# A change to a kernel

A Trainium2 kernel in Tile for eight cores. Each change is traced through the code before it is run; then its result is given, and at the end why.

## The inputs

From the reference program:

~~~python
kernel_name = 'mk_seq_postln_d1_jaxref_r4_5dc73c'
_drawn_inputs = setup_float32
def setup_float32(seed: int=0):
    np.random.seed(seed)
    _w = jnp.asarray
    def _L0_attn_setup():
        import jax, jax.numpy as jnp
        import numpy as np
        B, L, D = (8, 1024, 256)
        key = jax.random.key(0)
        k1, k2, k3, k4, k5 = jax.random.split(key, 5)
        s = 1.0 / np.sqrt(D)
        return {'x': jax.random.normal(k1, (B, L, D), dtype=jnp.float32), 'Wg': jax.random.uniform(k2, (1, D), dtype=jnp.float32, minval=-s, maxval=s), 'bg': jax.random.uniform(k3, (1,), dtype=jnp.float32, minval=-s, maxval=s), 'Wout': jax.random.uniform(k4, (D, D), dtype=jnp.float32, minval=-s, maxval=s), 'bout': jax.random.uniform(k5, (D,), dtype=jnp.float32, minval=-s, maxval=s)}
    _L0_attn_in = _L0_attn_setup()
    def _L0_ffn_setup():
        import jax, jax.numpy as jnp
        import numpy as np
        DIM = 256
        def _reference_tuple_inner(x, W_r, W_k, W_v, mu_r, mu_k):
            B, T, C = x.shape
            x_prev = jnp.concatenate([jnp.zeros((B, 1, C), x.dtype), x[:, :-1, :]], axis=1)
            xr = mu_r * x + (1.0 - mu_r) * x_prev
            xk = mu_k * x + (1.0 - mu_k) * x_prev
            r = jax.nn.sigmoid(jnp.einsum('btc,dc->btd', xr, W_r))
            k = jnp.einsum('btc,dc->btd', xk, W_k)
            k_act = jnp.square(jax.nn.relu(k))
            out = r * jnp.einsum('btc,dc->btd', k_act, W_v)
            new_state = x[:, -1, :]
            return (out, new_state)
        key = jax.random.key(0)
        ks = jax.random.split(key, 6)
        B, T, C = (8, 512, DIM)
        x = jax.random.normal(ks[0], (B, T, C), dtype=jnp.float32)
        s = 1.0 / np.sqrt(C)
        W_r = jax.random.uniform(ks[1], (C, C), jnp.float32, -s, s)
        W_k = jax.random.uniform(ks[2], (C, C), jnp.float32, -s, s)
        W_v = jax.random.uniform(ks[3], (C, C), jnp.float32, -s, s)
        mu_r = jax.random.uniform(ks[4], (C,), jnp.float32)
        mu_k = jax.random.uniform(ks[5], (C,), jnp.float32)
        return {'x': x, 'W_r': W_r, 'W_k': W_k, 'W_v': W_v, 'mu_r': mu_r, 'mu_k': mu_k}
    _L0_ffn_in = _L0_ffn_setup()
    _d = {'L0_attn_x': _L0_attn_in['x'], 'L0_attn_Wg': _L0_attn_in['Wg'], 'L0_attn_bg': _L0_attn_in['bg'], 'L0_attn_Wout': _L0_attn_in['Wout'], 'L0_attn_bout': _L0_attn_in['bout'], 'L0_ffn_W_r': _L0_ffn_in['W_r'], 'L0_ffn_W_k': _L0_ffn_in['W_k'], 'L0_ffn_W_v': _L0_ffn_in['W_v'], 'L0_ffn_mu_r': _L0_ffn_in['mu_r'], 'L0_ffn_mu_k': _L0_ffn_in['mu_k']}
    _x0 = _d['L0_attn_x']
    _d['L0_attn_x'] = jax.random.normal(jax.random.fold_in(jax.random.key(0), 1), (2, 2048, 256), dtype=_x0.dtype)
    del _x0
    return _d
def setup_float32(seed=0):
    import zlib
    import numpy as np
    out = dict(_drawn_inputs(seed))
    spreads = {}
    factors = {'L0_ffn_W_r': 3.084, 'L0_ffn_mu_r': 6.452}
    for name, (base, spread) in spreads.items():
        noise = np.random.default_rng([zlib.crc32(name.encode()), seed]).standard_normal(out[name].shape)
        drawn = base * np.exp(spread * noise) if base else spread * noise
        out[name] = jnp.asarray(drawn.astype(out[name].dtype))
    for name, factor in factors.items():
        out[name] = (out[name] * factor).astype(out[name].dtype)
    return out
def setup_inputs():
    return {k: jnp.asarray(v).astype(jnp.bfloat16) for k, v in setup_float32(0).items()}
~~~

## The kernel

This version passes the check below.

~~~python
from contextlib import ExitStack
from concourse import bass, mybir
from concourse.libnrt import (
    PhysicalAddress,
    get_dma_mask_from_physical,
    logical_to_physical_core_id,
)
from concourse.masks import make_identity
BF = mybir.dt.bfloat16
F32 = mybir.dt.float32
ACT = mybir.ActivationFunctionType
OP = mybir.AluOpType
POOL = mybir.EngineType.Pool
SP = mybir.EngineType.SP
NODE = 128
P = 128
T = 512
C = 256
NT = 4
EPS = 1e-5
N_WARM = 4
def input_shard_spec():
    return {"L0_attn_x": ("core_a", ("core_b", "hbm"), None)}
def _phys(node_id_4):
    return [logical_to_physical_core_id(lg, node_id_4, trn_type="TRN2") for lg in range(NODE)]
def _mask(src, dst, taken, n):
    free = get_dma_mask_from_physical(src, dst) & ~taken
    es = [e for e in range(16) if free >> e & 1][:n]
    assert len(es) == n
    return sum(1 << e for e in es)
def kernel(tc, ins, outs):
    nc = tc.nc
    x = ins["L0_attn_x"]
    out = outs[0]
    n_arms = NODE if _phys(0) == _phys(1) else 4 * NODE
    H = T // 2
    with ExitStack() as es:
        cst = es.enter_context(tc.sbuf_pool(name="cst", bufs=1))
        sb = es.enter_context(tc.sbuf_pool(name="sb", bufs=1))
        wk = es.enter_context(tc.sbuf_pool(name="wk", bufs=8))
        ps = es.enter_context(tc.psum_pool(name="ps", bufs=1))
        es.enter_context(
            tc.manual_schedule(
                engines={
                    mybir.EngineType.PE,
                    mybir.EngineType.Activation,
                    mybir.EngineType.DVE,
                    mybir.EngineType.Pool,
                }
            )
        )
        def bank(shape, dt, name, at):
            return ps.tile(shape, dt, name=name, tag=at)
        rcvE = sb.tile([7, C], BF, name="rcvE")
        rcvP = sb.tile([6, 2], F32, name="rcvP")
        rcvX = sb.tile([1, C], BF, name="rcvX")
        dumE = sb.tile([1, 6, C], BF, name="dumE")
        dumP = sb.tile([6, 2], F32, name="dumP")
        dumX = sb.tile([1, C], BF, name="dumX")
        gat = [sb.tile([P, 8, C], BF, name=f"gat{j}") for j in range(NT)]
        o = [sb.tile([P, C], BF, name=f"o{j}") for j in range(NT)]
        xn = sb.tile([P, NT, C], BF, name="xn")
        xv = x[0].rearrange("(j p) c -> p j c", p=P)
        for i in range(2):
            nc.sync.dma_start(out=xn[:, 2 * i : 2 * i + 2, :], in_=xv[:, 2 * i : 2 * i + 2, :])
        wg = cst.tile([P, 2], BF, name="wg")
        bg = cst.tile([P, 1], BF, name="bg")
        wnat = {}
        mus = {}
        def load_w(k):
            w = cst.tile([P, 2, C], BF, name="n_" + k)
            nc.sync.dma_start(out=w[:], in_=ins[k].rearrange("(h p) c -> p h c", p=P))
            wnat[k] = w
        def load_mu(k):
            m = cst.tile([P, 2], BF, name="b_" + k)
            nc.sync.dma_start(out=m[:], in_=ins[k].rearrange("(h p) -> p h", p=P))
            mus[k] = m
        load_w("L0_attn_Wout")
        load_w("L0_ffn_W_k")
        load_mu("L0_ffn_mu_k")
        load_mu("L0_ffn_mu_r")
        load_w("L0_ffn_W_r")
        load_w("L0_ffn_W_v")
        warm = cst.tile([P, T], BF, name="warm")
        nc.vector.memset(warm[:], 0.0)
        scr = cst.tile([P, 1], F32, name="scr")
        nc.scalar.activation(scr[:], warm[:, 0:1], ACT.Sigmoid)
        nc.gpsimd.dma_start(out=wg[:], in_=ins["L0_attn_Wg"][0].rearrange("(h p) -> p h", p=P))
        nc.gpsimd.dma_start(out=bg[:], in_=ins["L0_attn_bg"][None, :].broadcast_to([P, 1]))
        imp = cst.tile([P, H], BF, name="imp")
        nc.vector.memset(imp[:, P:H], 0.0)
        make_identity(nc, imp[:, 0:P])
        ident = imp[:, 0:P]
        nc.vector.memset(rcvE[:], 0.0)
        nc.vector.memset(rcvP[:], 1.0)
        nc.vector.memset(rcvX[:], 0.0)
        ones = cst.tile([1, P], BF, name="ones")
        nc.vector.memset(ones[:], 1.0)
        cAc = sb.tile([7, T], BF, name="cAc")
        nc.vector.memset(cAc[:], 1.0)
        mhalf = cst.tile([P, 2], F32, name="mhalf")
        nc.vector.memset(mhalf[:], -0.5)
        wps = bank([P, T], F32, "wps", "w")
        def warm_pe(t, n, w=T):
            for _ in range(n):
                nc.tensor.matmul(t[:, 0:w], warm[:, 0:P], warm[:, 0:w], start=True, stop=True)
        warm_pe(wps, N_WARM)
        with tc.collective(
            replica_groups=[list(range(8))],
            shared_outs=[t[:] for t in (rcvE, rcvP, rcvX, dumE, dumP, dumX, *gat)],
            sems=6 + NT,
        ) as cc:
            semE, semP, semX = cc.sems[0:3]
            semL = cc.sems[3]
            semG = cc.sems[4:]
            def arms(engines):
                for arm in tc.SwitchCoreId(engines, n=n_arms):
                    phys = _phys(arm.node_id_4 & 1)
                    r = arm.logical % 8
                    yield phys, arm.logical - r, r
            def send(phys, src, dst, out_ap, in_ap, sem, mask):
                pa = PhysicalAddress.from_phys(phys[dst])
                cc.remote_dma(
                    out_ap, in_ap, remote_sem=sem, local_sem=semL, pid=pa.pnc, routing_id=pa.rid, dma_engine_mask=mask
                )
            nc.sync.dma_start(out=rcvE[6:7, :], in_=ins["L0_attn_bout"][None, :])
            xT = sb.tile([P, 2, T], BF, name="xT")
            wgb = cst.tile([P, 2, P], BF, name="wgb")
            fbg = cst.tile([P, 2], F32, name="fbg")
            for h in range(2):
                nc.gpsimd.tensor_copy(wgb[:, h, :], wg[:, h : h + 1].broadcast_to([P, P]))
            nc.gpsimd.tensor_scalar(fbg[:, 1:2], bg[:], -1.0, None, OP.mult)
            nc.gpsimd.tensor_copy(fbg[:, 0:1], bg[:])
            for t in range(2):
                for h in range(2):
                    pt = bank([P, H], BF, f"pt{t}{h}", f"y{2 * t + h}")
                    for i in range(2):
                        nc.tensor.transpose(pt[:, i * P : (i + 1) * P], xn[:, 2 * t + i, h * P : (h + 1) * P], ident)
                    cp = nc.scalar.copy if h == 0 else nc.vector.tensor_copy
                    cp(xT[:, h, t * H : (t + 1) * H], pt[:])
            def w_transpose(k, at):
                pt = bank([P, 2, C], BF, "wpt" + k, at)
                for i in range(2):
                    for q in range(2):
                        nc.tensor.transpose(pt[:, i, q * P : (q + 1) * P], wnat[k][:, q, i * P : (i + 1) * P], ident)
                return pt
            wop = w_transpose("L0_attn_Wout", "r0")
            woT = cst.tile([P, 2, C], BF, name="woT")
            nc.vector.tensor_copy(woT[:], wop[:])
            a = sb.tile([P, T], F32, name="a")
            g = sb.tile([P, NT], F32, name="g")
            def gate(t):
                z = bank([P, H], F32, f"z{t}", f"r{1 + t}")
                for h in range(2):
                    nc.tensor.matmul(z[:], wgb[:, h, :], xT[:, h, t * H : (t + 1) * H], start=h == 0, stop=h == 1)
                nc.scalar.activation(a[:, t * H : (t + 1) * H], z[:], ACT.Sigmoid, bias=fbg[:, 1:2], scale=-1.0)
            gate(0)
            zc = bank([P, NT], F32, "zc", "w")
            for j in range(NT):
                for h in range(2):
                    nc.tensor.matmul(
                        zc[:, j : j + 1], xT[:, h, j * P : (j + 1) * P], wg[:, h : h + 1], start=h == 0, stop=h == 1
                    )
            nc.scalar.activation(g[:], zc[:], ACT.Sigmoid, bias=fbg[:, 0:1])
            gate(1)
            A = [sb.tile([P, H if j % 2 == 0 else P], BF, name=f"A{j}") for j in range(NT)]
            for j in range(NT):
                lo = j * P
                n = A[j].shape[1]
                nc.vector.tensor_tensor_scan(A[j][:], a[:, lo : lo + n], imp[:, 0:n], 0.0, OP.mult, OP.add)
            xw = sb.tile([P, NT, C], BF, name="xw")
            for j in range(NT):
                xp = bank([P, C], F32, f"xp{j}", f"r{j}" if j < 3 else "w")
                for h in range(2):
                    nc.tensor.matmul(xp[:], xT[:, h, j * P : (j + 1) * P], woT[:, h, :], start=h == 0, stop=h == 1)
                nc.scalar.mul(xw[:, j, :], xp[:], g[:, j : j + 1])
            y = [bank([P, C], F32, f"y{j}", f"y{j}") for j in range(NT)]
            def acc(j, lhsT, rhs, start=False):
                nc.tensor.matmul(y[j][:], lhsT, rhs, start=start, stop=True, skip_group_check=True)
            def dec(i, j):
                off = (j - i) * P
                return A[i][:, off : off + P]
            sc = sb.tile([1, 2, 6], BF, name="sc")
            nc.gpsimd.tensor_copy(sc[:, 0, :], a[0:1, 0:1].broadcast_to([1, 6]))
            pa = sb.tile([1, 1], F32, name="pa")
            cb = sb.tile([1, 1], F32, name="cb")
            nc.gpsimd.tensor_tensor(pa[:], a[0:1, 0:1], a[0:1, H : H + 1], OP.mult)
            nc.gpsimd.tensor_tensor(
                sc[:, 1, :], pa[:].broadcast_to([1, 6]), A[0][0:1, H - 1 : H].broadcast_to([1, 6]), OP.mult
            )
            m12 = {}
            def mu_split(mk):
                mc = cst.tile([P, 2], F32, name="mc_" + mk)
                md = cst.tile([P, 2], F32, name="md_" + mk)
                nc.gpsimd.tensor_copy(mc[:], mus[mk][:])
                nc.gpsimd.tensor_scalar(md[:], mc[:], -1.0, 1.0, OP.mult, OP.add)
                m12[mk] = (mc, md)
            mu_split("L0_ffn_mu_k")
            nc.gpsimd.tensor_tensor(cb[:], a[0:1, H : H + 1], A[2][0:1, H - 1 : H], OP.mult)
            mu_split("L0_ffn_mu_r")
            def resid(j):
                acc(j, ident, xn[:, j, :], start=True)
            resid(0)
            resid(1)
            acc(0, dec(0, 0), xw[:, 0, :])
            acc(1, dec(0, 1), xw[:, 0, :])
            bc = bank([6, T], F32, "bc", "r1")
            nc.tensor.matmul(bc[:, 0:H], sc[:, 0, :], A[0][0:1, :], start=True, stop=True)
            nc.tensor.matmul(bc[:, H:T], sc[:, 1, :], A[2][0:1, :], start=True, stop=True)
            pp = sb.tile([6, 1], F32, name="pp")
            nc.vector.tensor_copy(pp[:], bc[:, T - 1 : T])
            ewA = bank([1, C], F32, "ewA", "r0")
            nc.tensor.matmul(ewA[:], A[0][:, H - 1 : H], xw[:, 0, :], start=True, stop=False)
            nc.tensor.matmul(ewA[:], A[1][:, P - 1 : P], xw[:, 1, :], start=False, stop=True)
            payEA = sb.tile([1, C], BF, name="payEA")
            nc.vector.tensor_scalar(payEA[:], ewA[:], cb[:], None, OP.mult)
            ew = bank([1, C], F32, "ew", "r2")
            nc.tensor.matmul(ew[:], A[2][:, H - 1 : H], xw[:, 2, :], start=True, stop=False)
            nc.tensor.matmul(ew[:], A[3][:, P - 1 : P], xw[:, 3, :], start=False, stop=True)
            payEB = sb.tile([1, C], BF, name="payEB")
            nc.scalar.copy(payEB[:], ew[:])
            payA = sb.tile([1, C], BF, name="payA")
            nc.scalar.mul(payA[:], ewA[:], a[0:1, H : H + 1])
            acc(1, dec(1, 1), xw[:, 1, :])
            wkp = w_transpose("L0_ffn_W_k", "w")
            resid(2)
            resid(3)
            for j in (2, 3):
                for i in range(2, j + 1):
                    acc(j, dec(i, j), xw[:, i, :])
            wrp = w_transpose("L0_ffn_W_r", "r2")
            for phys, base, r in arms([POOL]):
                s, me = r % 4, base + r
                b4 = base + r - s
                taken = 0
                for d in (1, 2):
                    dst = b4 + (s + d) % 4
                    m = _mask(phys[me], phys[dst], taken, 1)
                    taken |= m
                    tgt = rcvP if s + d < 4 else dumP
                    n = 4 if d == 1 else 2
                    send(phys, me, dst, tgt[6 - n : 6, d - 1 : d], pp[0:n, :], semP, m)
                masks = []
                for d in (1, 2, 3):
                    dst = b4 + (s + d) % 4
                    masks.append(_mask(phys[me], phys[dst], taken, 1))
                    taken |= masks[-1]
                for half, pay in enumerate((payEA, payEB)):
                    for d in (1, 2, 3):
                        row = 2 * (d - 1) + half
                        tgt = rcvE[row : row + 1, :] if s + d < 4 else dumE[0:1, row, :]
                        send(phys, me, b4 + (s + d) % 4, tgt, pay[:], semE, masks[d - 1])
            wk1 = cst.tile([P, 2, C], BF, name="wk1")
            wk2 = cst.tile([P, 2, C], BF, name="wk2")
            wr1 = cst.tile([P, 2, C], BF, name="wr1")
            wr2 = cst.tile([P, 2, C], BF, name="wr2")
            wvT = cst.tile([P, 2, C], BF, name="wvT")
            def evac_k1(i):
                nc.vector.tensor_scalar(wk1[:, i, :], wkp[:, i, :], m12["L0_ffn_mu_k"][0][:, i : i + 1], None, OP.mult)
            evac_k1(0)
            nc.scalar.mul(wk1[:, 1, :], wkp[:, 1, :], m12["L0_ffn_mu_k"][0][:, 1:2])
            for i in range(2):
                nc.scalar.mul(wk2[:, i, :], wkp[:, i, :], m12["L0_ffn_mu_k"][1][:, i : i + 1])
            for m, w in enumerate((wr1, wr2)):
                for i in range(2):
                    nc.scalar.mul(w[:, i, :], wrp[:, i, :], m12["L0_ffn_mu_r"][m][:, i : i + 1])
            cc.wait_inc(semP, 2, acquire=[rcvP[:], dumP[:]])
            for lo in (0, H):
                nc.vector.tensor_scalar(
                    cAc[0:6, lo : lo + H], bc[:, lo : lo + H], rcvP[:, 0:1], rcvP[:, 1:2], OP.mult, OP.mult
                )
            cc.wait_inc(semE, 6, acquire=[rcvE[:], dumE[:]])
            def corr(j):
                acc(j, cAc[:, j * P : (j + 1) * P], rcvE[:])
            corr(0)
            corr(1)
            for j in (2, 3):
                acc(j, A[2][0:1, (j - 2) * P : (j - 1) * P], payA[:])
            corr(2)
            corr(3)
            wvp = w_transpose("L0_ffn_W_v", "w")
            nc.scalar.copy(wvT[:], wvp[:])
            wps2 = bank([P, T], F32, "wps2", "r0")
            warm_pe(wps2, 5)
            x1 = sb.tile([P, NT, C], BF, name="x1")
            x1T = sb.tile([P, 2, T + 2], BF, name="x1T")
            st1 = {}
            def bn1(j):
                st = wk.tile([P, 6], F32, name="st")
                nc.vector.bn_stats(st[:], y[j][:])
                st1[j] = st
            def ag1(j):
                mv = wk.tile([P, 2], F32, name="mv")
                nc.vector.bn_aggr(mv[:], st1[j][:])
                st1[j] = mv
            def ve1(j):
                mv = st1[j]
                ve = wk.tile([P, 1], F32, name="ve")
                rs = wk.tile([P, 1], F32, name="rs")
                nc.vector.tensor_scalar(ve[:], mv[:, 1:2], EPS, None, OP.add)
                nc.gpsimd.tensor_tensor(rs[:], ve[:], mhalf[:, 0:1], OP.pow)
                st1[j] = (mv[:, 0:1], rs[:])
            def norm1(j):
                m, rs = st1[j]
                nc.vector.tensor_scalar(x1[:, j, :], y[j][:], m, rs, OP.subtract, OP.mult)
            pts = {}
            def tr1(j, cp):
                pts[j] = bank([P, 2, P], BF, "x1pt", ("r2", "r0", "r1", "r2")[j])
                for h in range(2):
                    nc.tensor.transpose(pts[j][:, h, :], x1[:, j, h * P : (h + 1) * P], ident)
                if cp is not None:
                    ev1(j, cp)
            def ev1(j, cp):
                cp(x1T[:, :, 2 + j * P : 2 + (j + 1) * P], pts[j][:])
            def send_x():
                for phys, base, r in arms([POOL]):
                    s, me = r % 4, base + r
                    dst = base + r - s + (s + 1) % 4
                    tgt = rcvX if s < 3 else dumX
                    send(phys, me, dst, tgt[:], x1[P - 1 : P, 3, :], semX, _mask(phys[me], phys[dst], 0, 1))
            def halo():
                cc.wait_inc(semX, 1, acquire=[rcvX[:], dumX[:]])
                hp = bank([P, 2], F32, "hp", "r2")
                for h in range(2):
                    nc.tensor.matmul(hp[:, h : h + 1], rcvX[:, h * P : (h + 1) * P], ones[:, 0:1], start=True, stop=True)
                nc.vector.tensor_copy(x1T[:, :, 1:2], hp[:])
            kps, rps, kas, rgs, vps, st2, y2s = {}, {}, {}, {}, {}, {}, {}
            where = {0: ("y1", "w"), 1: ("y0", "r0"), 2: ("y3", "r1"), 3: ("y0", "r0")}
            where_v = {1: "y2", 2: "r2", 3: "y3", 0: "r1"}
            def mm_k(j, parts=(0, 1), kr=(0, 1)):
                srcs = [[x1T[:, h, 2 - p + j * P : 2 - p + (j + 1) * P] for h in range(2)] for p in range(2)]
                if 0 in parts and 0 in kr:
                    kps[j] = bank([P, 2, P], F32, "kp", where[j][0])
                    rps[j] = bank([P, C], F32, "rp", where[j][1])
                def mm(out_, lhsT, rhs, first):
                    nc.tensor.matmul(out_, lhsT, rhs, start=first, stop=True, skip_group_check=True)
                for p in parts if 0 in kr else ():
                    for q in range(2):
                        for h in range(2):
                            w = (wk1, wk2)[p]
                            mm(kps[j][:, q, :], w[:, h, q * P : (q + 1) * P], srcs[p][h], p == 0 and q == 0 and h == 0)
                for p in parts if 1 in kr else ():
                    for h in range(2):
                        mm(rps[j][:], srcs[p][h], (wr1, wr2)[p][:, h, :], p == 0 and h == 0)
            def dve_k(j):
                kr = wk.tile([P, 2, P], BF, name="kr")
                ka = wk.tile([P, 2, P], BF, name="ka")
                nc.scalar.activation(kr[:], kps[j][:], ACT.Relu)
                nc.vector.tensor_tensor(ka[:], kr[:], kr[:], OP.mult)
                kas[j] = ka
            def act_k(j):
                kr = wk.tile([P, 2, P], BF, name="kr")
                ka = wk.tile([P, 2, P], BF, name="ka")
                nc.scalar.activation(kr[:], kps[j][:], ACT.Relu)
                nc.scalar.activation(ka[:], kr[:], ACT.Square)
                kas[j] = ka
            def act_r(j):
                rg = wk.tile([P, C], F32, name="rg")
                nc.scalar.activation(rg[:], rps[j][:], ACT.Sigmoid)
                rgs[j] = rg
            def mm_v(j):
                vp = bank([P, C], F32, "vp", where_v[j])
                for q in range(2):
                    nc.tensor.matmul(vp[:], kas[j][:, q, :], wvT[:, q, :], start=q == 0, stop=q == 1)
                vps[j] = vp
            def dve_y1(j):
                rv = wk.tile([P, C], BF, name="rv")
                nc.vector.tensor_tensor(rv[:], vps[j][:], rgs[j][:], OP.mult)
                y2s[j] = rv
            def dve_add(j):
                y2 = wk.tile([P, C], BF, name="y2")
                nc.vector.tensor_tensor(y2[:], y2s[j][:], x1[:, j, :], OP.add)
                y2s[j] = y2
            def dve_bn(j):
                st = wk.tile([P, 6], F32, name="st")
                nc.vector.bn_stats(st[:], y2s[j][:])
                st2[j] = st
            def dve_ag(j):
                mv = wk.tile([P, 2], F32, name="mv")
                nc.vector.bn_aggr(mv[:], st2[j][:])
                st2[j] = mv
            def dve_ve(j, act=False):
                mv = st2[j]
                ve = wk.tile([P, 1], F32, name="ve")
                rs = wk.tile([P, 1], F32, name="rs")
                nm = None
                nc.vector.tensor_scalar(ve[:], mv[:, 1:2], EPS, None, OP.add)
                nc.gpsimd.tensor_tensor(rs[:], ve[:], mhalf[:, 0:1], OP.pow)
                if act:
                    mn = wk.tile([P, 1], F32, name="mn")
                    nm = wk.tile([P, 1], F32, name="nm")
                    nc.vector.tensor_scalar(mn[:], mv[:, 0:1], -1.0, None, OP.mult)
                    nc.gpsimd.tensor_tensor(nm[:], mn[:], rs[:], OP.mult)
                st2[j] = (mv, rs, nm)
            def norm2(j):
                mv, rs, nm = st2[j]
                if nm is None:
                    nc.vector.tensor_scalar(o[j][:], y2s[j][:], mv[:, 0:1], rs[:], OP.subtract, OP.mult)
                else:
                    nc.scalar.activation(o[j][:], y2s[j][:], ACT.Identity, bias=nm[:], scale=rs[:])
            HP = P // 2
            PIECES = {
                1: ((semG[1], 0, HP), (semG[5], HP, P)),
                2: ((semG[2], 0, P),),
                3: ((semG[3], 0, P),),
                0: ((semG[0], 0, HP), (semG[4], HP, P)),
            }
            def send_o(*tiles):
                for phys, base, r in arms([POOL]):
                    me = base + r
                    if r:
                        for j, (sem, lo, hi) in ((j, piece) for j in tiles for piece in PIECES[j]):
                            send(
                                phys, me, base, gat[j][lo:hi, r, :], o[j][lo:hi, :], sem,
                                get_dma_mask_from_physical(phys[me], phys[base]),
                            )
            ca, cv = nc.scalar.copy, nc.vector.tensor_copy
            bn1(0)
            ag1(0)
            bn1(1)
            ve1(0)
            ag1(1)
            ve1(1)
            bn1(2)
            norm1(0)
            tr1(0, ca)
            ag1(2)
            norm1(1)
            tr1(1, ca)
            ve1(2)
            bn1(3)
            ag1(3)
            ve1(3)
            mm_k(0, (0,))
            mm_k(1, kr=(0,))
            norm1(2)
            tr1(2, None)
            norm1(3)
            dve_k(1)
            ev1(2, ca)
            mm_k(1, kr=(1,))
            act_r(1)
            tr1(3, ca)
            send_x()
            mm_v(1)
            mm_k(2, kr=(0,))
            act_k(2)
            halo()
            mm_k(2, kr=(1,))
            dve_y1(1)
            act_r(2)
            dve_add(1)
            dve_bn(1)
            dve_ag(1)
            dve_ve(1)
            mm_k(3, kr=(0,))
            act_k(3)
            mm_v(2)
            mm_k(0, (1,), kr=(0,))
            act_k(0)
            mm_k(3, kr=(1,))
            mm_v(3)
            act_r(3)
            mm_k(0, (1,), kr=(1,))
            act_r(0)
            mm_v(0)
            dve_y1(2)
            norm2(1)
            send_o(1)
            dve_add(2)
            dve_bn(2)
            dve_y1(3)
            dve_ag(2)
            dve_add(3)
            dve_ve(2)
            dve_bn(3)
            dve_y1(0)
            dve_ag(3)
            norm2(2)
            send_o(2)
            dve_add(0)
            dve_ve(3)
            dve_bn(0)
            dve_ag(0)
            norm2(3)
            send_o(3)
            dve_ve(0)
            norm2(0)
            send_o(0)
            outv = out.rearrange("b (s j p) c -> j p (b s) c", s=4, j=NT, p=P)
            for phys, base, r in arms([POOL, SP]):
                if r == 0:
                    total = sum(get_dma_mask_from_physical(phys[base + q], phys[base]).bit_count() for q in range(1, 8))
                    for j in (1, 2, 3, 0):
                        nc.sync.dma_start(out=outv[j, :, 0, :], in_=o[j][:])
                        for sem, lo, hi in PIECES[j]:
                            cc.wait_inc(sem, total, acquire=[gat[j][lo:hi]])
                            nc.sync.dma_start(out=outv[j, lo:hi, 1:8, :], in_=gat[j][lo:hi, 1:8, :])
                nloc = 9
                if r:
                    per = get_dma_mask_from_physical(phys[base + r], phys[base]).bit_count()
                    nloc += per * sum(len(v) for v in PIECES.values())
                cc.wait_inc(
                    semL, nloc, block_collective=True,
                    acquire_for_writing=[pp[:], payEA[:], payEB[:], x1[:], *(t[:] for t in o)],
                )
~~~

## The check

Each version is built for the chip and then run in the instruction-level simulator with its race detector on. The run must end, and the outputs must be finite and agree with the reference within bounds. A version can fail by a data race, a semaphore race, a deadlock, NaN or inf, wrong values, a read of memory that it has not written, or a refusal by the build. The simulator fills memory that was never written with NaN and refuses most reads of bytes that still belong to an earlier tile. Tile gives a tile its slot at its first write; tiles of one tag take their slots in the order in which the code first writes them, while other ready work may be reordered; a deadlock over slots is found when the kernel is built.

## Change 1, to the kernel above

~~~diff
--- before.py
+++ after.py
@@ -108,7 +108,7 @@
         with tc.collective(
             replica_groups=[list(range(8))],
             shared_outs=[t[:] for t in (rcvE, rcvP, rcvX, dumE, dumP, dumX, *gat)],
-            sems=6 + NT,
+            sems=4 + 2 * NT,
         ) as cc:
             semE, semP, semX = cc.sems[0:3]
             semL = cc.sems[3]
@@ -398,13 +398,11 @@
                     nc.vector.tensor_scalar(o[j][:], y2s[j][:], mv[:, 0:1], rs[:], OP.subtract, OP.mult)
                 else:
                     nc.scalar.activation(o[j][:], y2s[j][:], ACT.Identity, bias=nm[:], scale=rs[:])
+            outv = out.rearrange("b (s j p) c -> j p (b s) c", s=4, j=NT, p=P)
+            def store_own(j):
+                nc.scalar.dma_start(out=outv[j, :, 0, :], in_=o[j][:])
             HP = P // 2
-            PIECES = {
-                1: ((semG[1], 0, HP), (semG[5], HP, P)),
-                2: ((semG[2], 0, P),),
-                3: ((semG[3], 0, P),),
-                0: ((semG[0], 0, HP), (semG[4], HP, P)),
-            }
+            PIECES = {j: ((semG[2 * j], 0, HP), (semG[2 * j + 1], HP, P)) for j in range(NT)}
             def send_o(*tiles):
                 for phys, base, r in arms([POOL]):
                     me = base + r
@@ -445,54 +443,56 @@
             mm_v(1)
             mm_k(2, kr=(0,))
             act_k(2)
-            halo()
+            dve_y1(1)
+            dve_add(1)
             mm_k(2, kr=(1,))
-            dve_y1(1)
             act_r(2)
-            dve_add(1)
             dve_bn(1)
             dve_ag(1)
-            dve_ve(1)
             mm_k(3, kr=(0,))
             act_k(3)
             mm_v(2)
+            dve_ve(1)
+            halo()
+            dve_y1(2)
             mm_k(0, (1,), kr=(0,))
             act_k(0)
             mm_k(3, kr=(1,))
+            act_r(3)
             mm_v(3)
-            act_r(3)
-            mm_k(0, (1,), kr=(1,))
-            act_r(0)
-            mm_v(0)
-            dve_y1(2)
             norm2(1)
             send_o(1)
             dve_add(2)
             dve_bn(2)
+            mm_k(0, (1,), kr=(1,))
+            act_r(0)
+            mm_v(0)
+            store_own(1)
             dve_y1(3)
             dve_ag(2)
+            dve_ve(2)
             dve_add(3)
-            dve_ve(2)
+            dve_y1(0)
             dve_bn(3)
-            dve_y1(0)
-            dve_ag(3)
             norm2(2)
             send_o(2)
+            store_own(2)
+            dve_ag(3)
             dve_add(0)
             dve_ve(3)
             dve_bn(0)
             dve_ag(0)
+            dve_ve(0)
             norm2(3)
             send_o(3)
-            dve_ve(0)
+            store_own(3)
             norm2(0)
             send_o(0)
-            outv = out.rearrange("b (s j p) c -> j p (b s) c", s=4, j=NT, p=P)
+            store_own(0)
             for phys, base, r in arms([POOL, SP]):
                 if r == 0:
                     total = sum(get_dma_mask_from_physical(phys[base + q], phys[base]).bit_count() for q in range(1, 8))
                     for j in (1, 2, 3, 0):
-                        nc.sync.dma_start(out=outv[j, :, 0, :], in_=o[j][:])
                         for sem, lo, hi in PIECES[j]:
                             cc.wait_inc(sem, total, acquire=[gat[j][lo:hi]])
                             nc.sync.dma_start(out=outv[j, lo:hi, 1:8, :], in_=gat[j][lo:hi, 1:8, :])
~~~

### Trace

1. Hunks in order.
 - `sems=4 + 2 * NT` sizes the semaphore list.
 - `outv` moves up, and `store_own(j)` adds an ACT-queue DMA from `o[j]` to `outv[j, :, 0, :]`.
 - `PIECES` becomes two halves for every tile, over `semG[0..7]`.
 - The stage list is reordered: `dve_y1(1)`, `dve_add(1)`, `dve_ve(1)`, `halo()`, `dve_y1(2)`, `act_r(3)`, the tile-0 `mm_k`/`act_r`/`mm_v` and several DVE steps move. This touches PSUM tags y0, y1, y2, y3, r0, r1, r2, w and the `wk` pool.
 - Four `store_own` calls are inserted.
 - The SP store of `o[j]` leaves the final arm.

2. Semaphores. With NT = 4, `sems` goes from 10 to 12. `cc.sems[0:3]` and `cc.sems[3]` stay, and `cc.sems[4:]` has 8 entries. `PIECES[0]` uses semG[0], semG[1]; `PIECES[3]` uses semG[6], semG[7]. Every index is below 8 and none repeats. Each receiver wait is for `total`, the sum of the seven senders' mask counts, and each sender sends each piece once under the same mask. On a sender, `nloc` adds `per * sum(len(v) ...)` = 8 pieces times `per`, which follows the new dictionary. The constant 9 is still 2 sends on semP, 6 on semE and 1 on semX. These counts agree.

3. `store_own`. The definition uses `o`, `out`, `NT` and `P`, all defined earlier. Each call comes after its `norm2(j)`: `store_own(1)` after `norm2(1)`, and so on. `o[j]` is a Tile tile, so the DVE write to DMA read is a tracked dependency. The later `send_o` only reads `o[j]`. An ACT-issued plain bf16 copy from SBUF to DRAM is a legal HWDGE form by the Trainium skill's DMA page. The store is now outside the `if r == 0` arm, so every core writes block 0 of its own `out`. Whether outputs of cores other than `r == 0` are compared lies outside the printed lines. On core 0 the bytes are the same as before, and the gather writes rows 1:8, which are disjoint.

4. Does the halo column still arrive before its reader? `halo()` writes `x1T[:, :, 1:2]`. The source for part p = 1 starts at column 1 + j*P. Tile 2 starts at 257 and tile 3 at 385, so moving `halo()` behind `mm_k(2, kr=(1,))` and `mm_k(3, kr=(0,))` removes no needed write. Only `mm_k(0, (1,), ...)` reads column 1, and it still stands after `halo()`. The values are safe in that respect.

5. Which PSUM slot does `halo()` use? `hp = bank([P, 2], F32, "hp", "r2")`. The pool is `ps` with `bufs=1`, so tag r2 has a single slot. The r2 users in this part of the new order are:
 - `tr1(3, ca)`: `x1pt` for j = 3, tag `("r2", "r0", "r1", "r2")[3]`, evacuated immediately by `ev1(3, ca)` on ACT.
 - `mm_v(2)`: `vp` with `where_v[2]` = "r2".
 - `halo()`: `hp`.

 In the old order it was `x1pt` 3, then `hp`, then `vp` 2, and `hp`'s reader `nc.vector.tensor_copy(x1T[:, :, 1:2], hp[:])` stood before `mm_v(2)`. Now `vp` 2 is first.

6. When is `vp` 2 released? Its only reader is `dve_y1(2)`, `nc.vector.tensor_tensor(rv[:], vps[j][:], rgs[j][:], OP.mult)`. The new list reads:
 - `mm_v(2)`
 - `dve_ve(1)`
 - `halo()`
 - `dve_y1(2)`

 So `hp`'s first write, on PE, comes in the code before the last read of the tile holding its slot.

7. Could the engines sort this out at run time? PE and DVE are both in the `manual_schedule` engine set, so each executes its instructions in the written order. The order on DVE is: `ve` of `dve_ve(1)`, then `tensor_copy` from `hp`, then the multiply of `dve_y1(2)`. The waits are then:
 - PE: the first `hp` matmul needs slot r2, so it waits for the release of `vp` 2, which follows the DVE multiply.
 - DVE: the multiply stands behind the `tensor_copy` from `hp` on the same queue.
 - DVE: that `tensor_copy` reads `hp`, so it waits for the PE `hp` matmuls.

 This is a closed cycle of three edges: matmul to multiply (slot), multiply to copy (queue order), copy to matmul (data). The Trainium skill states on its PSUM page that VectorE's queue is strict FIFO and TensorE's matmuls start and complete in program order, so hardware gives no escape either.

8. Is there another r2 slot, or a different first-write order? `bank` passes `tag=at` to one pool with `bufs=1`; nothing else supplies a buffer. Tiles of one tag are first written in code order, and `vp` 2 is first written by `mm_v(2)`, ahead of `hp`. `mm_v(2)` itself waits only for `kas[2]`, from `act_k(2)`, which precedes it, so `vp` 2 does take the slot. No path frees it before `dve_y1(2)`.

9. Remaining moved stages, for the same pattern.
 - `mm_v(3)` on y3 follows `kp` 2, read by `act_k(2)` earlier.
 - `mm_k(3)` takes y0 after `dve_k(1)` read `kp` 1, and r0 after `act_r(1)`.
 - `mm_v(0)` on r1 follows `rp` 2, read by `act_r(2)` earlier.
 - `act_r(3)` now precedes `mm_v(3)` but stands after `mm_k(3, kr=(1,))`, its producer.
 - `dve_y1(1)` needs `mm_v(1)` and `act_r(1)`, both earlier.
 - `dve_y1(3)` and `dve_y1(0)` stand after their `mm_v` and `act_r`.

 None of these repeats the cycle; only r2 has a reader left behind the next owner.

10. Weighing. The semaphore counts, the halo column and the new stores raise nothing that comes sooner. The r2 cycle is present on every core and on every schedule, since both queues are in fixed order and the slot is single. A slot deadlock is found while the kernel is built, before any value or race can appear. The forecast is a deadlock over tag r2 between `hp` and `vp` of tile 2.

Verdict before the run: it deadlocks (chance of passing: 3 in 100).

### Result

The version deadlocked.

~~~text
concourse.bass_interp.DeadlockException: Deadlock detected!
Tile hp_5080 (needed by I-5081, InstMatmult from kernel.py::325) is waiting for a slot of tag 'r2' of pool 'ps' (bufs=1); all of that tag's slots are held by vp_5072.
If the tiles on a line above must be live at the same time, raise bufs= for their tag or give some of them another tag.
Core 0, ins I-5082, InstMatmult from kernel.py::325 deadlocked waiting for instruction I-5081, InstMatmult from kernel.py::325 to start in instruction I-5082
Core 0, ins I-5083, InstTensorCopy from kernel.py::326 deadlocked waiting for instruction I-5081, InstMatmult from kernel.py::325 to complete in instruction I-5083
Core 0, ins I-5083, InstTensorCopy from kernel.py::326 deadlocked waiting for instruction I-5082, InstMatmult from kernel.py::325 to complete in instruction I-5083
Core 0, ins I-5085, InstTensorTensor from kernel.py::368 deadlocked waiting for instruction I-5083, InstTensorCopy from kernel.py::326 to start in instruction I-5085
Core 0, ins I-5086, InstMatmult from kernel.py::336 deadlocked waiting for instruction I-5083, InstTensorCopy from kernel.py::326 to complete in instruction I-5086
Core 0, ins I-5086, InstMatmult from kernel.py::336 deadlocked waiting for instruction I-5082, InstMatmult from kernel.py::325 to start in instruction I-5086
Core 0, ins I-5087, InstMatmult from kernel.py::336 deadlocked waiting for instruction I-5083, InstTensorCopy from kernel.py::326 to complete in instruction I-5087
Core 0, ins I-5087, InstMatmult from kernel.py::336 deadlocked waiting for instruction I-5086, InstMatmult from kernel.py::336 to start in instruction I-5087
Core 0, ins I-5088, InstMatmult from kernel.py::336 deadlocked waiting for instruction I-5
~~~

## Trying a fix

Steps 5 to 8 found this fault: hp_5080 waits at I-5081 for the only 'r2' slot, held by vp_5072, whose reader is I-5085 at kernel.py::368, queued behind copy I-5083. The repair must put `dve_y1(2)` before `halo()`; all eight banks are tagged already.

~~~diff
--- before.py
+++ after.py
@@ -454,6 +454,6 @@
             mm_v(2)
             dve_ve(1)
+            dve_y1(2)
             halo()
-            dve_y1(2)
             mm_k(0, (1,), kr=(0,))
             act_k(0)
~~~

`dve_y1(2)` needs only `mm_v(2)` and `act_r(2)`, both written earlier and neither reading column 1, so it can release r2 before the first `hp` matmul. `halo()` still precedes its reader `mm_k(0, (1,), kr=(0,))`, and the other tags have readers before their next owners. What remains is a fault the build never reached: twelve semaphores, or the ACT stores now made on every core. Both look sound, so passing is likely. Chance of passing: 88 in 100.

The patched version passed the check.

The run confirms that the build completes and the check passes with `dve_y1(2)` ahead of `halo()`; the patched version was not run on a chip. The patch cures the fault and gives up only the written order copy before multiply. The try's "must put `dve_y1(2)` before `halo()`" is too strong: giving `hp` the tag "y2" would also serve, since `dve_y1(1)` reads that tag's last tile before `halo()`.

## Why change 1 failed

The rule that decides the case comes from the code and the message: on a single-slot tag, the last reader of the earlier tile must not stand, on an engine kept in written order, behind the reader of the next tile.

Before the change, `halo()` stood before `mm_v(2)`. The copy out of `hp` then freed the slot before `vp` of tile 2 needed it.

On a chip. The build stops while the instructions are being ordered, so no program exists and nothing reaches a chip.

The trace in hindsight. Steps 5 to 8 reached the real cause; step 7 decided it with the three edges slot, queue order and data.

One step overstates. Step 8 says `mm_v(2)` "waits only for `kas[2]`". Its matmuls also read `wvT`, and its r2 slot must first be freed by `ev1(3, ca)`. Both producers stand earlier in the code, so the conclusion holds. Step 3 speaks of "the later `send_o`", but each `send_o(j)` stands before its `store_own(j)`; both only read `o[j]`, so nothing turns on it.

The recounts stand: 10 to 12 semaphores, 8 pieces, 9 fixed sends, first columns 257 and 385. Step 3 leaves open whether other cores' outputs are compared, resting on unprinted lines; the patched version keeps those stores and passes, so that doubt is settled for the check only. The trace named no second fault, and the run showed none.

To carry over. When stages of a hand-ordered schedule are moved, list for each single-slot PSUM tag its tiles in order of first write, and check that the last reader of each stands, on its own engine, before every instruction that waits for the next tile, directly or through another engine. Check too that nothing this last reader needs is queued behind the next tile's first write.
